# A change to a kernel

A Trainium2 kernel in raw Bass. Each change is traced through the code before it is run; then its result is given, and at the end why.

## The inputs

The reference program's inputs, by name, type and shape:

~~~text
L0_attn_hidden_states: float32 [2, 512, 512]
L0_attn_qkv_w: float32 [512, 1536]
L0_attn_qkv_b: float32 [1536]
L0_attn_out_w: float32 [512, 512]
L0_attn_out_b: float32 [512]
L0_ffn_W_gate: float32 [1376, 512]
L0_ffn_W_up: float32 [1376, 512]
L0_ffn_W_down: float32 [512, 1376]
L1_attn_Win: float32 [64, 512]
L1_attn_bin: float32 [64]
L1_attn_ln1_w: float32 [4, 64]
L1_attn_ln1_b: float32 [4, 64]
L1_attn_phz_re: float32 [4, 64]
L1_attn_phz_im: float32 [4, 64]
L1_attn_lc_re: float32 [4, 64]
L1_attn_lc_im: float32 [4, 64]
L1_attn_sc_lin: float32 [4, 64]
L1_attn_ln2_w: float32 [4, 64]
L1_attn_ln2_b: float32 [4, 64]
L1_attn_W1: float32 [4, 256, 64]
L1_attn_b1: float32 [4, 256]
L1_attn_W2: float32 [4, 64, 256]
L1_attn_b2: float32 [4, 64]
L1_attn_lnl_w: float32 [64]
L1_attn_lnl_b: float32 [64]
L1_attn_Wout: float32 [512, 64]
L1_attn_bout: float32 [512]
L1_ffn_w_gate: float32 [8, 170, 64]
L1_ffn_w_up: float32 [8, 170, 64]
L1_ffn_w_down: float32 [8, 64, 170]
~~~

## The kernel

This version passes the check below. Parts that the changes do not touch are left out, as marked.

~~~python
import numpy as np
import concourse.bass as bass
from concourse import mybir
f32 = mybir.dt.float32
f32r = mybir.dt.float32r
bf16 = mybir.dt.bfloat16
ALU = mybir.AluOpType
ACT = mybir.ActivationFunctionType
AX = mybir.AxisListType
P = 128
B, S, E, H = 2, 512, 512, 32
D = E // H
NT = S // P
KC = E // P
FC = 11
GROUPS = 8
ROWS = 48
HEAD_ROWS = ROWS + 2
PAIRS = 16
EPS = 1e-5
MASK_L, MASK_R = 652.0, -408.0
DEPTH, C1, F1 = 4, 64, 256
OCT, H8 = 8, 170
HID1 = OCT * H8
def oct_signs():
    s = np.zeros((8, 8, 8), np.float32)
    s[0, 0, 0] = 1.0
    for i in range(1, 8):
        s[0, i, i] = s[i, 0, i] = 1.0
        s[i, i, 0] = -1.0
    for a, b, c in [(1, 2, 3), (1, 4, 5), (1, 7, 6), (2, 4, 6), (2, 5, 7), (3, 4, 7), (3, 6, 5)]:
# ... lines 32 to 41 stand in the diff
U_DOWN, U_OUT = 34, 45
UNITS = U_OUT + KC
Q_UNIT, K_UNIT, V_UNIT = (0, 8, 12, 18), (1, 9, 13, 19), 2
FFN_UNIT = [6, 7, 10, 11, 14, 15, 16, 17] + list(range(20, 34))
IN_FRONT = 3 * KC
FILL = 6
TRIPLES = (U_DOWN - FILL) * KC
JOBS = U_DOWN - KC
QK_OF = {**{u: (0, c) for c, u in enumerate(Q_UNIT)}, **{u: (1, c) for c, u in enumerate(K_UNIT)}}
FFN_OF = {u: w for w, u in enumerate(FFN_UNIT)}
COPIED = [u for u in sorted(QK_OF) if u >= FILL]
def job(u):
# ... lines 54 to 64 stand in the diff
    return [FILL + k // KC for k in triples_in(s - 1) if k % KC == KC - 1]
def unit_slot(u):
    return triple_slot(KC * (u - FILL) + KC - 1) if u >= FILL else -1
def raw_in_slot(s):
    return [u for u in range(RAW_HEAD, U_DOWN + RAW) if max(0, unit_slot(min(u - 9, U_DOWN - 1)) + 1) == s]
def split_in_slot(s):
    return [u for u in range(FILL, U_DOWN + SPLIT) if (unit_slot(u - SPLIT) + 1 + (u >= U_DOWN) if u - SPLIT >= FILL else 0) == s]
def rest_in_slot(s):
    return [u for u in sorted(QK_OF) if u >= FILL and unit_slot(u) + 4 == s]
# ... lines 74 to 80 stand in the diff
def parted_in(s):
    early = {SCORE_SLOTS - 5: 0, SCORE_SLOTS - 3: 1}
    f = down_in(s + 2)
    return early.get(s, f if f is not None and f >= 2 else None)
# ... lines 85 to 101 stand in the diff
    at = {}
    for s in range(SLOTS):
        if ctx_in(s) is not None:
            at["ctx", ctx_in(s)] = len(at)
        if max_in(s) is not None:
            at["max", max_in(s)] = len(at)
        for kc in turns_in(s):
            at["xn", kc] = len(at)
        for kc in context_in(s):
            at["ctxf", kc] = len(at)
    return at
TURN = turn_order()
TURNS = len(TURN)
def turn_banks():
    banks = list(range(KC))
    for b in range(B):
        banks += [x % 2 if kind in ("xn", "ctxf") else 0 for kind, x in TURN]
    banks += [2 * (kc % 2) for kc in range(KC)]
    return [(k, banks[:n].count(k)) for n, k in enumerate(banks)]
TURN_BANK = turn_banks()
HI_BY_ACT = FILL + 3
RAW_HEAD = 12
RAW, SPLIT = 4, 5
# ... lines 125 to 131 stand in the diff
FLAT = OCT * H8 * C1 // P
HCOLS = FC * P
SIGN = oct_signs()
PRE, ENTRY = 4, [("norm", 5), ("prep", 2), ("rows", 3), ("turn", 0, 1), ("turn", 1, 1), ("turn", 2, 1), ("turn", 3, 2), ("proj", 2)]
LAYER = [("var", 0, 3), ("spread", 0, 2), ("scan", 0, 4), ("unturn", 0, 3), ("conv", 0, 2),
         ("var", 1, 3), ("spread", 1, 1), ("mlp", 1, 0, 1), ("mlp", 1, 1, 1), ("mlpout", 1, 2)]
MORE = {("unturn", 2), ("unturn", 4), ("var", 5)}
LAST = [("var", 2 * DEPTH, 3), ("spread", 2 * DEPTH, 2), ("last", 0, 2), ("last", 1, 2), ("last", 2, 2), ("last", 3, 0)]
def items1():
    out = []
    for b in range(B):
        out += [("hid", b, f, m, half) for f in range(FC) for m in range(2) for half in range(2)]
        out += [("down", b, pr, f) for pr in range(2) for f in range(FC)]
    return out
def steps1():
    items = items1()
    seq, n = [], 0
    def take(k):
        nonlocal n
        for _ in range(k):
# ... lines 152 to 168 left out
DOWN_HI = [unit_slot(U_DOWN - SPLIT + n) + 1 if n < SPLIT else min(SCORE_SLOTS - 3 + n, LAST_DOWN) for n in range(FC + KC)]
# ... lines 170 to 175 left out
def program(nc, A, out):
    at = [0]
    def sb(name, shape, dt, offset=None):
        size = int(np.prod(shape[1:])) * (2 if dt == bf16 else 4)
        if offset is None:
            offset = at[0]
            at[0] += (size + 31) // 32 * 32
        return nc.alloc_sbuf_tensor_at(name, shape, dt, offset=BASE + offset)
# ... lines 184 to 188 left out
    o_bias = at[0]
    rope_cos = sb("rope_cos", [P, S], f32)
    rope_sin = sb("rope_sin", [P, S], f32)
    at[0] += E * 4
# ... lines 193 to 197 left out
    b1v = sb("b1v", [P, 2 * DEPTH], f32)
    b1n = sb("b1n", [P, 2 * DEPTH], f32)
    b2c = sb("b2c", [P, DEPTH + 1], f32)
    b2sum = sb("b2sum", [P, DEPTH + 1], f32)
    win_mean = sb("win_mean", [P, KC], f32)
    lim_neg = sb("lim_neg", [P, 4], f32)
    w2_mean = sb("w2_mean", [P, 2 * DEPTH], f32)
    polar_v = sb("polar_v", [P, 10, 4], f32)
    decay = sb("decay", [P, 4], f32)
    abs_sums = sb("abs_sums", [P, 3], f32)
    theta = sb("theta", [P, 2, 3], f32)
    scales = sb("scales", [P, 4], f32)
    X = sb("X", [P, NT, E], f32)
    o_xn = at[0]
    xn_hi = sb("xn_hi", [P, KC, S], f32r)
    xn_lo = sb("xn_lo", [P, KC, S], f32r)
# ... lines 214 to 222 stand in the diff
    o_up = at[0]
    turned_rows = [sb(f"turned_rows{t}", [P, S], f32) for t in range(2)]
    rows_hi = [sb(f"rows_hi{t}", [P, S], f32r) for t in range(2)]
    rows_lo = [sb(f"rows_lo{t}", [P, S], f32r) for t in range(2)]
    o_q = at[0]
    q_st = [sb(f"q_st{n}", [P, 2, S], f32r) for n in range(3)]
    o_v = at[0]
    V = sb("V", [P, NT, H * 32], f32)
    o_ctx = at[0]
    ctx_rows = sb("ctx_rows", [P, NT, E], f32)
# ... lines 233 to 239 stand in the diff
    ctx_sums = sb("ctx_sums", [P, 512], f32)
    raw = [sb(f"raw{n}", [P, 512], f32) for n in range(RAW)]
    w_hi = [sb(f"w_hi{n}", [P, 512], f32r) for n in range(SPLIT)]
    w_lo = [sb(f"w_lo{n}", [P, 512], f32r) for n in range(SPLIT)]
    gate_tanh = sb("gate_tanh", [P, 512], f32)
    gate_silu = sb("gate_silu", [P, 512], f32)
    causal = sb("causal", [P, S], f32)
    row_max = sb("row_max", [P, 2, 8], f32)
    stat = sb("stat", [P, NT, 6], f32)
    mean_var = sb("mean_var", [P, NT, 2], f32)
    var_eps0 = sb("var_eps0", [P, NT], f32)
    rstd = sb("rstd", [P, NT], f32)
    rinv = sb("rinv", [P, 16], f32)
    assert BASE + at[0] <= nc.sbuf_usable_end, at[0]
    xn_first = sb("xn_first", [P, NT, E], f32, offset=o_h)
    xn_later = [sb(f"xn_later{b}", [P, NT, E], f32, offset=o_pt) for b in range(B)]
    x_next = sb("x_next", [P, NT, E], f32, offset=o_x)
    down_tanh = [sb(f"down_tanh{n}", [P, E], f32, offset=o_h + 2048 * n) for n in range(NT)]
    gate4 = [[sb(f"gate4{b}{n}", [P, E], f32, offset=o_pt + 10240 + 2048 * n) for n in range(NT)]
             for b in range(B)]
    hsh = [sb(f"hsh{n}", [P, S], f32r, offset=o_up + 4096 * n) for n in range(2)]
    hsl = [sb(f"hsl{n}", [P, S], f32r, offset=o_up + 4096 * n + 2048) for n in range(2)]
    ctx_hi = sb("ctx_hi", [P, KC, S], f32r, offset=o_v)
    ctx_lo = sb("ctx_lo", [P, KC, S], f32r, offset=o_v + 8192)
    tern_w = [sb(f"tern_w{w}", [P, FLAT], f32, offset=o_pt + 2720 * w) for w in range(3)]
    tern_over = [sb(f"tern_over{w}", [P, FLAT], f32, offset=o_pt + 2720 * (3 + w)) for w in range(3)]
    tern_pos = [sb(f"tern_pos{w}", [P, FLAT], f32r, offset=o_pt + 2720 * (6 + w)) for w in range(3)]
    tern_neg = [sb(f"tern_neg{w}", [P, FLAT], f32r, offset=o_pt + 2720 * (9 + w) if w < 2 else o_ctx) for w in range(3)]
    gate_w1 = sb("gate_w1", [P, KC, HCOLS], f32r, offset=o_qk)
    up_w1 = sb("up_w1", [P, KC, HCOLS], f32r, offset=o_up)
    down_w1 = sb("down_w1", [P, FC, E], f32r, offset=o_h)
    hidden1_T = sb("hidden1_T", [P, FC, S], f32, offset=o_pt)
    w1T = sb("w1T", [P, DEPTH, F1], f32, offset=o_pt + 22528)
    w2T = sb("w2T", [P, DEPTH, 2, C1], f32, offset=o_pt + 22528 + 4096)
    rotation = [sb(f"rotation{n}", [P, 2, S], f32, offset=(o_ctx, o_ctx + 4096, o_work + 18432)[n]) for n in range(3)]
    xm_hi = sb("xm_hi", [P, KC, S], f32r, offset=o_v)
    xm_lo = sb("xm_lo", [P, KC, S], f32r, offset=o_v + 8192)
# ... lines 277 to 281 left out
    wk = [sb(f"wk{n}", [P, S], f32, offset=o_work + 2048 * n) for n in range(9)]
    centre_s = sb("centre_s", [P, DEPTH, P], f32, offset=o_work + 22528)
    t1 = [sb(f"t1_{n}", [P, S], f32, offset=(o_work + 24576, o_qk + 22528)[n]) for n in range(2)]
# ... lines 285 to 300 left out
    def bank(name):
        return nc.alloc_psum_tensor(name, [P, 512], f32)[:, :]
    score_ps = nc.alloc_psum_tensor("score_ps", [P, 2, 512], f32)
    scoreT_ps = nc.alloc_psum_tensor("scoreT_ps", [P, 2, 512], f32)
# ... lines 305 to 307 left out
    turn_ps = [one_turn_ps, proj_ps[0], scoreT_ps[:, 1, :], ctx_ps]
    first_ps = [score_ps[:, 0, :], score_ps[:, 1, :]]
    down_ps = [score_ps[:, 1, :], scoreT_ps[:, 0, :], scoreT_ps[:, 1, :], score_ps[:, 0, :]]
    V_BANKS = [scoreT_ps[:, 0, :], scoreT_ps[:, 1, :], ctx_ps, one_turn_ps]
    out_ps = [proj_ps[1], ctx_ps, proj_ps[0], one_turn_ps]
    OUT_TILES = (3, 0, 1, 2)
    hid1_ps = [scoreT_ps[:, 0, :], proj_ps[1], proj_ps[0], ctx_ps]
    down1_ps = [[proj_ps[0], ctx_ps], [scoreT_ps[:, 0, :], proj_ps[1]]]
    chain_ps, entry_ps, spread_ps, small_ps = score_ps[:, 0, :], score_ps[:, 1, :], one_turn_ps, scoreT_ps[:, 1, :]
# ... lines 317 to 355 left out
    cols_set = sem("cols_set")
    score_done = sem("score_done")
    part_ready = sem("part_ready")
# ... lines 359 to 361 left out
    scoreT_done = sem("scoreT_done")
    probs_ready = sem("probs_ready")
    probs_masked = sem("probs_masked")
    pv_done = sem("pv_done")
# ... lines 366 to 379 left out
    tern_a = sem("tern_a")
    wp_ready = sem("wp_ready")
    tern_ready = sem("tern_ready")
# ... lines 383 to 435 left out
    rows_d = [[nc.dram_tensor(f"rows{t}{b}", (KC, 8, HEAD_ROWS, S), f32, kind="Internal").ap() for t in range(2)] for b in range(B)]
    arr_d = [nc.dram_tensor(f"arranged{w}", shape, f32, kind="Internal").ap() for w, shape in
             enumerate(((E, HCOLS), (E, HCOLS), (HCOLS, E)))]
# ... lines 439 to 462 left out
    def unit_free(n):
        b, u = divmod(n, UNITS)
# ... lines 465 to 478 left out
    def copied(b, key):
        return turn_released(use(b, key))
    def turn_released(n):
        k, before = TURN_BANK[n]
# ... lines 483 to 495 left out
    def job_released(b, n):
# ... lines 497 to 499 left out
        return proj_free, (JOBS - len(COPIED)) * b + sum(k not in copied_jobs for k in range(n + 1))
    with nc.Block() as block:
        @block.sync
        def _(sp):
            for t in range(NT):
                sp.dma_start(X[:, t, :], x_dram[0, t]).then_inc(x_in[t], 16)
                if t == NT - 1:
                    sp.dma_start(ident[:, :], A["ident"]).then_inc(ident_in, 16)
            copies = list(ARRANGE)
            def load(b, u):
                n = b * UNITS + u
                if n >= 2 * UNITS:
                    return
                if n >= RAW:
                    sp.wait_ge(unit_ready, n - RAW + 1)
                sp.dma_start(raw[n % RAW][:, :], w_dram[n % UNITS]).then_inc(raw_in[n % RAW], 16)
            def write_rows(b, u):
                t, c = QK_OF[u]
                r = rope_job(b, u)
                sp.wait_ge(rows_hi_ready, r + 1)
                for x in ((0, 2), (0, 1))[t]:
                    sp.dma_start(written(b, t, c, x), F32(rows_hi[t][:, :])).then_inc(rows_stored, 16)
                sp.wait_ge(rows_lo_ready, r + 1)
                sp.dma_start(written(b, t, c, (1, 2)[t]), F32(rows_lo[t][:, :])).then_inc(rows_stored, 16)
            def read_rows(b, g):
                n = GROUPS * b + g
                c, h = g // 2, 4 * (g % 2)
                sp.wait_ge(rows_stored, 96 * (KC * b + c + 1))
# ... lines 528 to 534 stand in the diff
                                     rows_d[b][t][c][h + hh:h + 4:2].rearrange("p r s -> r p s")).then_inc(stack_in[n % 3], 16)
            def write_edges(b):
                for t in range(2):
                    sp.dma_start(rows_d[b][t][:, :, 0:2, :], A["edges"][t]).then_inc(edges_in, 16)
            for b in range(B):
                for u in range(RAW if b else 0, RAW_HEAD):
                    load(b, u)
                    if b == 0 and u == 1:
                        for dst, src in ((qk_bias[:, :], A["qk_bias"]), (rope_cos[:, :], A["rope"][0]), (rope_sin[:, :], A["rope"][1])):
                            sp.dma_start(dst, src).then_inc(rope_in, 16)
                    if b == 0 and u == RAW - 1:
                        for dst, src in ((causal[:, :], A["causal"]), (v_bias[:, :], A["v_bias"]),
                                         (out_bias[:, :], outb_d.partition_broadcast(P))):
                            sp.dma_start(dst, src).then_inc(const_in, 16)
                        for w in range(3):
                            sp.dma_start(tern_w[w][:, :], A["tern_w"][w]).then_inc(wc_in, 16)
                        for dst, src in ((centre_m[:, :], A["centre"]), (seq_mean[:, :], A["seq_mean"]), (vec[:, :], A["vec"]),
                                         (b1v[:, :], A["b1v"])):
                            sp.dma_start(dst, src).then_inc(small_in, 16)
                    if b == 0 and u == RAW:
                        write_edges(0)
                    if u == 9:
                        write_rows(b, Q_UNIT[0])
                        write_rows(b, K_UNIT[0])
                read_rows(b, 0)
                for s in range(SCORE_SLOTS + 1):
# ... lines 561 to 564 left out
                    for x, u in enumerate(raw_in_slot(s)):
                        load(b, u)
                        if b == 0 and s == 0 and 1 <= x <= 3:
                            sp.wait_ge(wp_ready, x)
                            for half, src in enumerate((tern_pos[x - 1], tern_neg[x - 1])):
                                sp.dma_start(tern_d[x - 1][half].rearrange("(p n) -> p n", p=P), F32(src[:, :])).then_inc(tern_stored, 16)
                    if b == 0 and s == 3:
                        write_edges(1)
                    for x in range(copies_in(b, s)):
                        if b == 0 and len(copies) == len(ARRANGE):
                            sp.wait_ge(tern_stored, 96)
                        sp.dma_start(*copies.pop(0)).then_inc(arranged, 16)
                    if b == 1 and s in X_OUT:
                        if s == X_OUT[0]:
                            sp.wait_ge(combined, 2 * NT)
                        sp.dma_start(x2_d[0, X_OUT.index(s)], X[:, X_OUT.index(s), :]).then_inc(x2_stored, 16)
                    if b == 1 and s in X_BACK:
                        if s == X_BACK[0]:
                            sp.wait_ge(x2_stored, 16 * NT)
                        sp.dma_start(X[:, X_BACK.index(s), :], x_dram[1, X_BACK.index(s)]).then_inc(x_in[X_BACK.index(s)], 16)
# ... lines 585 to 587 left out
            sp.wait_ge(arranged, 16 * len(ARRANGE))
            sp.wait_ge(out_used, KC * B)
            sp.dma_start(winR[:, :, :], A["win"]).then_inc(win_in, 16)
            sp.dma_start(w1rows[:, :, :, :], A["w1rows"]).then_inc(beta_in, 16)
            sp.dma_start(beta_rows[:, :, :], A["ln2_b"].partition_broadcast(P)).then_inc(beta_in, 16)
            sp.wait_ge(combined, 2 * NT * B)
            down_rows = arr_d[W_DOWN].rearrange("(c p) e -> p c e", p=P)
            sp.dma_start(F32(down_w1[:, :TD_PART, :]), down_rows[:, :TD_PART, :]).then_inc(td_in[0], 16)
            sp.dma_start(F32(down_w1[:, TD_PART:, :]), down_rows[:, TD_PART:, :]).then_inc(td_in[1], 16)
            for t in range(B * NT - 1):
                b, i = divmod(t, NT)
                sp.wait_ge(fin, t + 1)
                sp.dma_start(out[b, i], X2[b][:, i, :]).then_inc(out_stored, 16)
            sp.wait_ge(fin, B * NT)
            sp.dma_start(out[B - 1, NT - 1][:, HALVES[0]], X2[B - 1][:, NT - 1, HALVES[0]]).then_inc(out_stored, 16)
            sp.wait_ge(out_stored, 16 * (B * NT + 1))
        @block.gpsimd
        def _(pool):
            nc.gpsimd.memset(half[:, :], -0.5).then_inc(ones_set, 1)
            nc.gpsimd.memset(V[:, :, :], 1.0).then_inc(ones_set, 1)
            def split(n):
                if not hi_by_act(n):
                    pool.wait_ge(raw_in[n % RAW], 16 * (n // RAW + 1))
                    if n >= SPLIT:
                        pool.wait_ge(*unit_free(n - SPLIT))
                    nc.gpsimd.tensor_scalar(w_hi[n % SPLIT][:, :], raw[n % RAW][:, :], 1.0, 0.0, ALU.mult, ALU.add).then_inc(hi_done, 1)
                pool.wait_ge(hi_done, n + 1)
                nc.gpsimd.tensor_tensor(w_lo[n % SPLIT][:, :], raw[n % RAW][:, :], F32(w_hi[n % SPLIT][:, :]),
                                        ALU.subtract).then_inc(unit_ready, 1)
            def rope_lo(b, u):
                t, r = QK_OF[u][0], rope_job(b, u)
                pool.wait_ge(rows_hi_ready, r + 1)
                if r >= 2:
# ... lines 621 to 627 stand in the diff
                    b0, j0 = divmod(PAIRS * b + j - 2, PAIRS)
                    pool.wait_ge(turned, use(b0, ("max", j0)) + 1)
                maxima = row_max[:, j % 2, :].rearrange("p (t h) -> p t h", t=NT)
                hi, lo = (max_cols[:, j % 2, :, x:34:32] for x in range(2))
                nc.gpsimd.tensor_scalar(hi, maxima, 1.0, 0.0, ALU.mult, ALU.add).then_inc(max_hi, 1)
# ... lines 633 to 647 stand in the diff
                pool.wait_ge(small_in, 64)
                re, im = vec[:, V_RE:V_RE + 4], vec[:, V_IM:V_IM + 4]
                steps = [0]
                def step(ins):
                    steps[0] += 1
                    ins.then_inc(ph_step, 1)
                    pool.wait_ge(ph_step, steps[0])
                t = [polar_v[:, n, :] for n in range(10)]
                step(nc.gpsimd.tensor_tensor(t[0], re, re, mult))
                step(nc.gpsimd.tensor_tensor(t[1], im, im, mult))
                step(nc.gpsimd.tensor_tensor(t[0], t[0], t[1], add))
                step(nc.gpsimd.tensor_scalar(t[1], t[0], 1e-37, 1e38, ALU.max, ALU.min))
                step(nc.gpsimd.tensor_tensor(t[2], t[1], half[:, 0:4], ALU.pow))
                step(nc.gpsimd.tensor_tensor(t[3], t[1], t[2], mult))
                step(nc.gpsimd.tensor_tensor(t[3], t[3], t[2], mult))
                step(nc.gpsimd.tensor_scalar(t[3], t[3], -0.5, 1.5, mult, add))
# ... lines 664 to 684 left out
            for b in range(B):
                u0 = UNITS * b
                for u in range(FILL):
# ... lines 688 to 690 left out
                    if b == 0 and u == 1:
                        nc.gpsimd.memset(F32(max_cols[:, :, :, :]), 0.0).then_inc(cols_set, 1)
# ... lines 693 to 696 left out
                rope_lo(b, K_UNIT[0])
                for s in range(SCORE_SLOTS + 2):
# ... lines 699 to 704 left out
                    if s and prob_in(s - 1):
# ... lines 706 to 719 left out
            def table_double(l, e):
                m, T = 1 << e, rotation[l % 3]
                base = l * (1 + 4 * 9) + 1 + 4 * e
                pool.wait_ge(tab_step, base)
                nc.gpsimd.tensor_scalar(tab_a[:, :, 0:m], T[:, :, 0:m], T[:, 0, m - 1:m], 1.0, mult, mult).then_inc(tab_step, 1)
                nc.gpsimd.tensor_scalar(tab_b[:, :, 0:m], T[:, :, 0:m], T[:, 1, m - 1:m], 1.0, mult, mult).then_inc(tab_step, 1)
                pool.wait_ge(tab_step, base + 2)
# ... lines 727 to 747 left out
            for step in STEPS1:
                if step[0] != "item":
                    chain = step[0]
                if step[0] == "item":
                    _, n, it = step
                    nxt = items1()[n + AHEAD] if n + AHEAD < len(items1()) else None
                    if nxt and nxt[0] == "down":
                        _, b, pr, f = nxt
# ... lines 756 to 769 left out
        @block.tensor
        def _(pe):
            def turn(b, key, blocks):
# ... lines 773 to 775 left out
                for c, src in enumerate(blocks):
# ... lines 777 to 780 left out
                nc.tensor.matmul(acc, ll, rh, start=False, stop=False)
                return nc.tensor.matmul(acc, lh, rl, start=False, stop=last)
            def unit(b, u):
                n = UNITS * b + u
                return w_hi[n % SPLIT], w_lo[n % SPLIT]
            def max_turn(b, j):
                pe.wait_ge(max_ready, PAIRS * b + j + 1)
                if PAIRS * b + j == 0:
                    pe.wait_ge(ident_rounded, 1)
                n = use(b, ("max", j))
                if TURN_BANK[n][1]:
                    pe.wait_ge(turn_done(n), TURN_BANK[n][1])
                for qt in range(NT):
                    m = nc.tensor.matmul(turn_bank(n)[0:34, qt * P:(qt + 1) * P], max_cols[:, j % 2, qt, :], ident_r[:, :], start=True, stop=True)
                m.then_inc(turned, 1)
            def stacks(b, j, hh):
# ... lines 797 to 813 stand in the diff
            def norm_turn(k, chunks=range(KC)):
                pe.wait_ge(xn_ready, NT * (k + 1))
                for kc in chunks:
                    n = norm_use(k, kc)
                    if TURN_BANK[n][1]:
                        pe.wait_ge(turn_done(n), TURN_BANK[n][1])
                    for t in range(NT):
                        m = nc.tensor.transpose(turn_bank(n)[:, t * P:(t + 1) * P], NORM[k][1][:, t, kc * P:(kc + 1) * P], ident[:, :])
                    m.then_inc(turned, 1)
            def job_part(b, u, kc):
                if kc == 0:
                    pe.wait_ge(unit_ready, UNITS * b + u + 1)
                    if job(u) >= 2:
                        pe.wait_ge(*job_released(b, job(u) - 2))
                    elif b:
                        pe.wait_ge(gate4_ready, NT * (b - 1) + job(u) + 1)
# ... lines 830 to 834 left out
            def fill(b, s):
# ... lines 836 to 847 left out
            for b in range(B):
                for u in (Q_UNIT[0], K_UNIT[0]):
# ... lines 850 to 856 left out
                    pe.wait_ge(asum_ready, 3)
                    nc.tensor.matmul(proj_ps[1][:, 0:3], V[:, 0, 0:P], abs_sums[:, :], start=True, stop=True).then_inc(tot_ready, 1)
                else:
                    pe.wait_ge(combined, 2 * NT * (b - 1) + NT)
                for kc in range(KC):
                    pe.wait_ge(unit_ready, UNITS * b + V_UNIT + kc + 1)
                    wh, wl = unit(b, V_UNIT + kc)
                    for i in range(NT):
                        c = slice(i * P, (i + 1) * P)
                        m = passes(V_BANKS[i], xn_hi[:, kc, c], xn_lo[:, kc, c], wh[:, :], wl[:, :], kc == 0, kc == KC - 1)
                        if kc == KC - 1:
                            m.then_inc(v_done, 1)
                    if kc < KC - 1:
                        m.then_inc(v_used, 1)
                if b == 0:
                    pe.wait_ge(theta_ready, 2)
# ... lines 873 to 895 stand in the diff
                    if context_in(s):
                        for kc in context_in(s):
                            turn(b, ("ctxf", kc), [ctx_rows[:, t, kc * P:(kc + 1) * P] for t in range(NT)])
                    if down_in(s) is not None:
                        f = down_in(s)
                        pe.wait_ge(hs_ready, FC * b + f + 1)
                        pe.wait_ge(unit_ready, UNITS * b + U_DOWN + f + 1)
                        if f == 0:
                            pe.wait_ge(probs_ready, TASKS * (b + 1))
                        wh, wl = unit(b, U_DOWN + f)
                        for t in range(NT):
                            c = slice(t * P, (t + 1) * P)
                            m = passes(down_ps[t], hsh[f % 2][:, c], hsl[f % 2][:, c], wh[:, :], wl[:, :], f == 0, f == FC - 1)
                        m.then_inc(down_used, 1)
                    if ctx_in(s) is not None:
                        g = ctx_in(s)
                        pe.wait_ge(ctx_copied, GROUPS * b + g + 1)
# ... lines 913 to 928 stand in the diff
                    if turns_in(s):
                        pe.wait_ge(*job_released(b, JOBS - 1))
                        norm_turn(b + 1, turns_in(s))
                for kc in range(KC):
                    pe.wait_ge(*copied(b, ("ctxf", kc)))
                    pe.wait_ge(unit_ready, UNITS * b + U_OUT + kc + 1)
                    wh, wl = unit(b, U_OUT + kc)
                    for x, i in enumerate(OUT_TILES):
                        if kc == 0 and x == 2:
                            pe.wait_ge(*copied(b, ("ctxf", KC - 2)))
                            pe.wait_ge(*copied(b, ("ctxf", KC - 1)))
                        c = slice(i * P, (i + 1) * P)
                        m = passes(out_ps[x], ctx_hi[:, kc, c], ctx_lo[:, kc, c], wh[:, :], wl[:, :], kc == 0, kc == KC - 1)
                        if x == NT - 1:
                            m.then_inc(out_used, 1)
# ... lines 944 to 1070 left out
        @block.scalar
        def _(act):
# ... lines 1073 to 1075 left out
            def max_out(b, j):
                n, g = use(b, ("max", j)), GROUPS * b + j // 2
                act.wait_ge(turned, n + 1)
                for hh in range(2):
                    m = nc.scalar.activation(q_st[g % 3][64 * hh:64 * hh + 2, j % 2, :], turn_bank(n)[32 * hh:32 * hh + 2, :], ACT.Copy)
# ... lines 1081 to 1098 left out
            def magnitudes():
                act.wait_ge(wc_in, 48)
                for w in range(3):
                    nc.scalar.activation(tern_over[w][:, :], tern_w[w][:, :], ACT.Abs, accum_out=abs_sums[:, w:w + 1]).then_inc(asum_ready, 1)
# ... lines 1103 to 1111 left out
            def ffn_tanh(b, u):
                w = FFN_OF[u]
                if w % 2 == 0:
# ... lines 1115 to 1118 left out
                    nc.scalar.activation(gate_tanh[:, :], proj_ps[job(u) % 2][:, :], ACT.Tanh, scale=0.5).then_inc(tanh_ready, 1)
# ... lines 1120 to 1125 left out
            for b in range(B):
                for u in range(5 if b else RAW, FILL):
                    split_hi(UNITS * b + u)
                rope_hi(b, Q_UNIT[0])
                split_hi(UNITS * b + FILL)
                rope_hi(b, K_UNIT[0])
                for u in range(FILL + 1, HI_BY_ACT):
                    split_hi(UNITS * b + u)
                act.wait_ge(ones_set, 2 + b)
                for i in range(NT):
                    act.wait_ge(v_done, NT * b + i + 1)
                    nc.scalar.activation(V[:, i, :].rearrange("p (h c) -> p h c", c=32)[:, :, 0:D],
                                         V_BANKS[i].rearrange("p (h d) -> p h d", d=D), ACT.Copy).then_inc(v_written, 1)
                if b == 0:
                    for w in range(3):
                        act.wait_ge(tern_ready, w + 1)
# ... lines 1142 to 1157 stand in the diff
                        if g:
                            act.wait_ge(turned, use(b, ("ctx", g - 1)) + 1)
                        nc.scalar.activation(ctx_sums[:, :], ctx_ps[:, :], ACT.Copy).then_inc(ctx_copied, 1)
                    for u in units_after(s):
                        if u in FFN_OF:
                            ffn_tanh(b, u)
                        else:
                            rope_copy(b, u)
                    for u in units_after(s - 2):
                        if u in QK_OF:
                            rope_hi(b, u)
                    if max_in(s) is not None:
                        max_out(b, max_in(s))
                    if parted_in(s) is not None:
                        f = parted_in(s)
                        if f == 0:
# ... lines 1174 to 1181 left out
                    if s == TASKS:
# ... lines 1183 to 1187 left out
                    if b == B - 1 and s == SCORE_SLOTS:
                        act.wait_ge(scoreT_done, TASKS * (b + 1))
# ... lines 1190 to 1206 left out
                for i in OUT_TILES:
                    nc.scalar.activation(down_tanh[i][:, :], down_ps[i], ACT.Tanh, scale=0.25).then_inc(down_tanh_ready, 1)
# ... lines 1209 to 1214 left out
            for step in STEPS1:
                kind = step[0]
                if kind == "item":
                    _, n, it = step
                    if it[0] == "hid" and it[3] == 0 and it[4] == 1:
                        _, b, f, _, _ = it
# ... lines 1221 to 1224 left out
                        nc.scalar.activation(t1[f % 2][:, :], hid1_ps[2 * n1 % 4], ACT.Silu, scale=scales[:, 0:1]).then_inc(silu1_made, 1)
                    nxt = items1()[n + AHEAD] if n + AHEAD < len(items1()) else None
                    if nxt and nxt[0] == "down":
                        _, b, pr, f = nxt
# ... lines 1229 to 1233 left out
                    if it[0] == "down" and it[3] == FC - 1:
                        _, b, pr, f = it
# ... lines 1236 to 1241 left out
                        for t in range(2):
                            if final:
                                act.wait_ge(tiles_done, t + 1)
                            if final and t:
                                for half in HALVES:
                                    nc.scalar.activation(gate1[b][:, 2 * pr + t, half], down1_ps[(pr + b) % 2][t][:, half], ACT.Silu,
                                                         scale=scales[:, 1:2]).then_inc(gate1_ready, 1)
                                continue
                            nc.scalar.activation(gate1[b][:, 2 * pr + t, :], down1_ps[(pr + b) % 2][t], ACT.Silu, scale=scales[:, 1:2]).then_inc(gate1_ready, 1)
# ... lines 1251 to 1259 left out
                elif kind == "spread" and step[1] % 2 == 0 and step[1] < 2 * DEPTH:
                    q = step[1]
                    l = q // 2
                    act.wait_ge(unit_made, q + 1)
                    nc.scalar.activation(act_rows[:, :], unit_rows[:, :], ACT.Silu, bias=vec[:, V_LN1 + 4 + l:V_LN1 + 5 + l],
                                         scale=vec[:, V_LN1 + l:V_LN1 + l + 1]).then_inc(silu_made, 1)
                elif kind == "mlp":
                    q, fc = step[1:]
                    l = q // 2
                    for b in range(B):
                        n = 4 * l + 2 * fc + b
                        act.wait_ge(mlp_done, n + 1)
                        c = 2 * l + fc
                        nc.scalar.activation(mlp_silu[2 * fc + b][:, :], mlp_ps[n % 4], ACT.Silu, bias=b1n[:, c:c + 1]).then_inc(mlp_silu_made, 1)
            act.wait_ge(fin, B * NT + 1)
            act.dma_start(out[B - 1, NT - 1][:, HALVES[1]], X2[B - 1][:, NT - 1, HALVES[1]]).then_inc(out_stored, 16)
        @block.vector
        def _(dve):
# ... lines 1278 to 1293 stand in the diff
                    dve.wait_ge(xb_in, 16 * k)
                if k:
                    dve.wait_ge(xn_ready, NT * k)
                for t in range(NT):
                    nc.vector.bn_stats(stat[:, t, :], NORM[k][0][:, t, :]).then_inc(stats, 1)
                for t in range(NT):
                    dve.wait_ge(stats, NT * k + t + 1)
                    nc.vector.bn_aggr(mean_var[:, t, :], stat[:, t, :]).then_inc(mv_ready, 1)
            def first_stats(t):
                dve.wait_ge(x_in[t], 16)
                nc.vector.bn_stats(stat[:, t, :], X[:, t, :]).then_inc(stats, 1)
                dve.wait_ge(stats, t + 1)
                nc.vector.bn_aggr(mean_var[:, t, :], stat[:, t, :]).then_inc(mv_ready, 1)
            def first_rows(t):
                dve.wait_ge(mv_ready, t + 1)
                dve.wait_ge(rstd_ready, t // 2 + 1)
# ... lines 1310 to 1361 left out
            def first_ropes(b):
                for u in (Q_UNIT[0], K_UNIT[0]):
# ... lines 1364 to 1372 left out
            for b in range(B):
# ... lines 1374 to 1392 left out
                for s in range(SLOTS):
                    if score_in(s):
                        row_maxima(b, s)
                    if ctx_in(s) is not None:
# ... lines 1397 to 1400 left out
                        if g:
                            dve.wait_ge(*copied(b, ("ctx", g - 1)))
# ... lines 1403 to 1405 left out
                        dve.wait_ge(rinv_ready, GROUPS * b + g + 1)
# ... lines 1407 to 1436 left out
                for x, i in enumerate(OUT_TILES):
# ... lines 1438 to 1441 left out
                for x, i in enumerate(OUT_TILES):
# ... lines 1443 to 1445 left out
                for x, i in enumerate(OUT_TILES):
# ... lines 1447 to 1450 left out
                for x, i in enumerate(OUT_TILES):
# ... lines 1452 to 1455 left out
                for x, i in enumerate(OUT_TILES):
# ... lines 1457 to 1501 left out
            def finish(t):
                b, i = divmod(t, NT)
# ... lines 1504 to 1510 left out
            def finish_halves():
                b, i, t = B - 1, NT - 1, B * NT - 1
                dve.wait_ge(last_kept, B * NT)
                for x, half in enumerate(HALVES):
# ... lines 1515 to 1518 left out
            for step in STEPS1:
                kind = step[0]
                if kind == "item":
                    _, n, it = step
                    if it[0] == "hid" and it[3] == 1 and it[4] == 1:
                        _, b, f, _, _ = it
# ... lines 1525 to 1556 left out
                elif kind == "scan":
                    l = step[1] // 2
                    C, Sn = rotation[l % 3][:, 0, :], rotation[l % 3][:, 1, :]
                    r = decay[:, l:l + 1].broadcast_to([P, S])
# ... lines 1561 to 1592 left out
def constants():
    half = D // 2
    inv_freq = (1.0 / np.float32(10000.0) ** (np.arange(half, dtype=np.float32) / np.float32(half))).astype(np.float32)
    ang = (np.arange(S, dtype=np.float32)[:, None] * inv_freq[None, :]).astype(np.float32)
    cos, sin = np.cos(ang).astype(np.float32), np.sin(ang).astype(np.float32)
    rope = np.stack([np.repeat(np.concatenate([cos, cos], 1).T, 8, 0), np.repeat(np.concatenate([sin, -sin], 1).T, 8, 0)])
    edges = np.zeros((2, KC, 8, 2, S), np.float32)
# ... lines 1600 to 1609 left out
def layout(inputs):
# ... lines 1611 to 1614 left out
    for t, place in enumerate((Q_UNIT, K_UNIT)):
        for c, u in enumerate(place):
# ... lines 1617 to 1620 left out
    for m, name in enumerate(("L0_ffn_W_gate", "L0_ffn_W_up")):
# ... lines 1622 to 1655 left out
def kernel(**inputs):
# ... lines 1657 to 1664 left out
    return r.results[0]["out"].reshape(B, S, E)
~~~

## The check

Each version is built for the chip and then run in the instruction-level simulator with its race detector on. The run must end, and the outputs must be finite and agree with the reference within bounds. A version can fail by a data race, a semaphore race, a deadlock, NaN or inf, wrong values, a read of memory that it has not written, or a refusal by the build. The simulator fills memory that was never written with NaN and refuses most reads of bytes that still belong to an earlier tile.

## Change 1, to the kernel above

~~~diff
--- before.py
+++ after.py
@@ -32,10 +32,10 @@
         for x, y, z in ((a, b, c), (b, c, a), (c, a, b)):
             s[x, y, z], s[y, x, z] = 1.0, -1.0
     return np.array([[s[i ^ k, i, k] for k in range(8)] for i in range(8)], np.float32)
-A_TILES = [[(3, 0)], [(2, 0), (0, 384)], [(1, 0)]]
-B_TILES = [[(0, 0)], [(1, 0), (3, 384)], [(2, 0)]]
-WIDTH = (512, 512, 256)
-TASKS = 3 * PAIRS
+A_TILES = [[(0, 3, 0)], [(0, 2, 0), (0, 0, 384)], [(0, 1, 0), (1, 1, 256)], [(1, 3, 0)], [(1, 2, 0), (1, 0, 384)]]
+B_TILES = [[(0, 0, 0)], [(0, 1, 0), (0, 3, 384)], [(0, 2, 0), (1, 2, 256)], [(1, 0, 0)], [(1, 1, 0), (1, 3, 384)]]
+PARTS = 5
+TASKS = PARTS * GROUPS
 LAG = 5
 SCORE_SLOTS = TASKS + LAG
 SLOTS = SCORE_SLOTS + FC + 1
@@ -54,11 +54,14 @@
     return u if u < V_UNIT else u - KC
 LAST_DOWN = SCORE_SLOTS + FC
 NORM_STATS, NORM_ROWS, NORM_TURN = SCORE_SLOTS + 3, SCORE_SLOTS + 5, SCORE_SLOTS + 7
-def t_col(hh, kt):
-    x = (0, 1, 2, 1)[kt]
-    return sum(2 * w for w in WIDTH[:x]) + WIDTH[x] * hh + (384 if kt == 3 else 0)
+def block_at(i, kt):
+    return next((x, c) for x, blocks in enumerate(B_TILES) for i0, kt0, c in blocks if (i0, kt0) == (i, kt))
 def triple_slot(k):
-    return max(-1, (k - IN_FRONT) * SCORE_SLOTS // (TRIPLES - IN_FRONT))
+    room = [290 - 43 * (s < TASKS) - 33 * (s >= LAG) - 71 * (s >= 11) for s in range(SCORE_SLOTS)]
+    if k < IN_FRONT:
+        return -1
+    part = (k - IN_FRONT) * sum(room)
+    return next(s for s in range(SCORE_SLOTS) if part < (TRIPLES - IN_FRONT) * sum(room[:s + 1]))
 def triples_in(s):
     return [k for k in range(TRIPLES) if triple_slot(k) == s]
 def units_after(s):
@@ -74,7 +77,7 @@
 def written_in(s):
     return [u for u in sorted(QK_OF) if u >= FILL and unit_slot(u) + 5 == s]
 def read_in(s):
-    return next((g for g in range(1, GROUPS) if (1 if g == 1 else max(6 * g - 6, unit_slot(K_UNIT[g // 2]) + 7)) == s), None)
+    return next((g for g in range(1, GROUPS) if (1 if g == 1 else max(PARTS * g - 5, unit_slot(K_UNIT[g // 2]) + 7)) == s), None)
 def down_in(s):
     f = s - (SCORE_SLOTS + 1)
     return f if 0 <= f < FC else None
@@ -85,17 +88,18 @@
 def context_in(s):
     return {LAST_DOWN - 1: (0, 1), LAST_DOWN: (2, 3)}.get(s, ())
 def score_in(s):
-    return divmod(s, 3) if s < TASKS else None
+    return divmod(s, PARTS) if s < TASKS else None
 def prob_in(s):
-    return divmod(s - LAG, 3) if 0 <= s - LAG < TASKS else None
+    return divmod(s - LAG, PARTS) if 0 <= s - LAG < TASKS else None
 def max_in(s):
-    j = s // 3 - 1
-    return j if s % 3 == 0 and 0 <= j < PAIRS else None
+    g, x = divmod(s, PARTS)
+    j = {3: 2 * g, 0: 2 * g - 1}.get(x, -1)
+    return j if 0 <= j < PAIRS else None
 def pv_in(s):
-    g, kt = divmod(s - 12, 6)
-    return (g, kt) if s >= 12 and g < GROUPS and kt <= NT else None
+    g, kt = divmod(s - 11, PARTS)
+    return (g, kt) if s >= 11 and g < GROUPS and kt <= NT else None
 def ctx_in(s):
-    return (s - 17) // 6 if s >= 17 and (s - 17) % 6 == 0 and (s - 17) // 6 < GROUPS else None
+    return (s - 16) // PARTS if s >= 16 and (s - 16) % PARTS == 0 and (s - 16) // PARTS < GROUPS else None
 def turns_in(s):
     return {NORM_TURN: (0, 1), NORM_TURN + 1: (2, 3)}.get(s, ())
 def turn_order():
@@ -125,7 +129,7 @@
 WARM = 10
 COPIES = (50, 49)
 def copies_in(b, s):
-    at = [9 + 43 * n // COPIES[b] for n in range(COPIES[b])]
+    at = [9 + 36 * n // COPIES[b] for n in range(COPIES[b])]
     return at.count(s)
 X_OUT, X_BACK = (24, 25, 26, 27), (32, 33, 34, 35)
 W_GATE, W_UP, W_DOWN = range(3)
@@ -214,9 +218,7 @@
     o_qk = at[0]
     k_st = [sb(f"k_st{n}", [P, 2, S], f32r) for n in range(3)]
     o_pt0 = at[0]
-    at[0] += 10240
-    max_cols = sb("max_cols", [P, 2, NT, 34], f32r)
-    at[0] = o_qk + 24576
+    at[0] += 12288
     o_x = at[0]
     by_cos = [sb(f"by_cos{t}", [P, S], f32) for t in range(2)]
     by_sin = [sb(f"by_sin{t}", [P, S], f32) for t in range(2)]
@@ -233,7 +235,10 @@
     o_tab = at[0]
     at[0] += 4096
     o_pt = at[0]
-    probs_T = [sb("probs_T0", [P, 2560], f32, offset=o_pt0)] + [sb(f"probs_T{n}", [P, 2560], f32) for n in range(1, 4)]
+    probs_T = [[sb(f"probs_T{n}{x}", [P, 2, 512], f32, offset=o_pt0 + 4096 * x if n == 0 and x < 3 else o_pt + 4096 * (PARTS * n + x - 3))
+                for x in range(PARTS)] for n in range(2)]
+    at[0] += 30720
+    max_cols = sb("max_cols", [P, 2, NT, 34], f32r)
     o_h = at[0]
     hidden_T = sb("hidden_T", [P, FC, S], f32)
     o_work = at[0]
@@ -528,7 +533,7 @@
                 if g == 0:
                     sp.wait_ge(edges_in, 32 * (b + 1))
                 if n >= 3:
-                    sp.wait_ge(scoreT_done, 6 * (n - 2))
+                    sp.wait_ge(scoreT_done, PARTS * (n - 2))
                 for t, stack in enumerate((q_st, k_st)):
                     for hh in range(2):
                         sp.dma_start(F32(stack[n % 3][64 * hh:64 * hh + HEAD_ROWS, :, :]),
@@ -621,7 +626,7 @@
                     pool.wait_ge(rows_stored, 96 * (r // 2))
                 nc.gpsimd.tensor_tensor(rows_lo[t][:, :], turned_rows[t][:, :], F32(rows_hi[t][:, :]), ALU.subtract).then_inc(rows_lo_ready, 1)
             def join_maxima(b, j):
-                pool.wait_ge(part_ready, TASKS * b + 3 * j + 3)
+                pool.wait_ge(part_ready, TASKS * b + PARTS * (j // 2) + (3, 5)[j % 2])
                 if PAIRS * b + j == 0:
                     pool.wait_ge(cols_set, 1)
                 if PAIRS * b + j >= 2:
@@ -633,15 +638,12 @@
                 pool.wait_ge(max_hi, PAIRS * b + j + 1)
                 nc.gpsimd.tensor_tensor(lo, maxima, F32(hi), ALU.subtract).then_inc(max_ready, 1)
             def keep_causal(b, s):
-                j, x = prob_in(s)
-                w = WIDTH[x]
-                c = t_col(0, x)
-                p = probs_T[(PAIRS * b + j) % 4][:, c:c + 2 * w]
-                halves = p.rearrange("p (h c) -> p h c", h=2)
+                g, x = prob_in(s)
                 pool.wait_ge(probs_ready, TASKS * b + s - LAG + 1)
-                for _, c in B_TILES[x]:
-                    m = nc.gpsimd.affine_select(out=halves[:, :, c:c + P], in_=halves[:, :, c:c + P], pattern=[[0, 2], [1, P]],
-                                                compare_op=ALU.is_ge, fill=0.0, base=0, channel_multiplier=-1)
+                for _, _, c in B_TILES[x]:
+                    block = probs_T[g % 2][x][:, :, c:c + P]
+                    m = nc.gpsimd.affine_select(out=block, in_=block, pattern=[[0, 2], [1, P]], compare_op=ALU.is_ge, fill=0.0,
+                                                base=0, channel_multiplier=-1)
                 m.then_inc(probs_masked, 1)
             def polar():
                 mult, add, sub = ALU.mult, ALU.add, ALU.subtract
@@ -797,17 +799,17 @@
                 n = (GROUPS * b + j // 2) % 3
                 rows = slice(64 * hh, 64 * hh + HEAD_ROWS)
                 return q_st[n][rows, j % 2, :], k_st[n][rows, j % 2, :]
-            def scores(b, j, x):
-                for part, (qt, c) in enumerate(A_TILES[x]):
+            def scores(b, g, x):
+                for part, (i, qt, c) in enumerate(A_TILES[x]):
                     for hh in range(2):
-                        q, k = stacks(b, j, hh)
+                        q, k = stacks(b, 2 * g + i, hh)
                         m = nc.tensor.matmul(score_ps[:, hh, c:c + (qt + 1) * P], q[:, qt * P:(qt + 1) * P], k[:, 0:(qt + 1) * P],
                                              start=part == 0, stop=True, skip_group_check=part > 0)
                 m.then_inc(score_done, 1)
-            def scores_T(b, j, x):
-                for part, (kt, c) in enumerate(B_TILES[x]):
+            def scores_T(b, g, x):
+                for part, (i, kt, c) in enumerate(B_TILES[x]):
                     for hh in range(2):
-                        q, k = stacks(b, j, hh)
+                        q, k = stacks(b, 2 * g + i, hh)
                         m = nc.tensor.matmul(scoreT_ps[:, hh, c:c + S - kt * P], k[:, kt * P:(kt + 1) * P], q[:, kt * P:],
                                              start=part == 0, stop=True, skip_group_check=part > 0)
                 m.then_inc(scoreT_done, 1)
@@ -873,23 +875,23 @@
                 fill(b, -1)
                 for s in range(SLOTS):
                     if score_in(s):
-                        j, x = score_in(s)
+                        g, x = score_in(s)
                         if s == 0:
                             pe.wait_ge(v_written, NT * (b + 1))
                             pe.wait_ge(*job_released(b, 1))
-                        if s % 6 == 0:
-                            n = GROUPS * b + j // 2
+                        if x == 0:
+                            n = GROUPS * b + g
                             pe.wait_ge(stack_in[n % 3], 64 * (n // 3 + 1))
                         if s:
                             pe.wait_ge(part_ready, TASKS * b + s)
-                        scores(b, j, x)
+                        scores(b, g, x)
                     if prob_in(s):
-                        j, x = prob_in(s)
-                        if x == 0:
-                            pe.wait_ge(*copied(b, ("max", j)))
+                        g, x = prob_in(s)
+                        if x in (0, 2):
+                            pe.wait_ge(*copied(b, ("max", 2 * g + x // 2)))
                         if s > LAG:
                             pe.wait_ge(probs_ready, TASKS * b + s - LAG)
-                        scores_T(b, j, x)
+                        scores_T(b, g, x)
                     fill(b, s)
                     if max_in(s) is not None:
                         max_turn(b, max_in(s))
@@ -913,16 +915,15 @@
                         turn(b, ("ctx", g), [ctx_sums[:, t * P:(t + 1) * P] for t in range(NT)])
                     if pv_in(s) and pv_in(s)[1] < NT:
                         g, kt = pv_in(s)
-                        gp = PAIRS * b + 2 * g
                         if kt == 0:
-                            pe.wait_ge(probs_masked, TASKS * b + 6 * g + 6)
+                            pe.wait_ge(probs_masked, TASKS * b + PARTS * (g + 1))
                             pe.wait_ge(v_written, NT * (b + 1))
                             if GROUPS * b + g:
                                 pe.wait_ge(ctx_copied, GROUPS * b + g)
                         for h in range(4):
-                            c = t_col(h % 2, kt)
+                            x, c = block_at(h // 2, kt)
                             m = nc.tensor.matmul(ctx_ps[32 * h:32 * h + 32, kt * P:S], V[:, kt, (4 * g + h) * 32:(4 * g + h + 1) * 32],
-                                                 probs_T[(gp + h // 2) % 4][:, c:c + S - kt * P], start=kt == 0, stop=kt == NT - 1,
+                                                 probs_T[g % 2][x][:, h % 2, c:c + S - kt * P], start=kt == 0, stop=kt == NT - 1,
                                                  skip_group_check=True)
                         if kt == NT - 1:
                             m.then_inc(pv_done, 1)
@@ -1142,16 +1143,14 @@
                         nc.scalar.activation(tern_pos[w][:, :], F32(tern_neg[w][:, :]), ACT.Copy, scale=-1.0).then_inc(wp_ready, 1)
                 for s in range(SLOTS):
                     if prob_in(s):
-                        j, x = prob_in(s)
-                        gp = PAIRS * b + j
-                        if x == 0 and gp >= 4:
-                            act.wait_ge(pv_done, (gp - 4) // 2 + 1)
-                        if x == 0 and j == 0:
+                        g, x = prob_in(s)
+                        n = GROUPS * b + g
+                        if x == 0 and n >= 2:
+                            act.wait_ge(pv_done, n - 1)
+                        if x == 0 and g == 0:
                             act.wait_ge(*((combined, 2 * NT * b) if b else (tern_stored, 96)))
                         act.wait_ge(scoreT_done, TASKS * b + s - LAG + 1)
-                        w, c = WIDTH[x], t_col(0, x)
-                        nc.scalar.activation(probs_T[gp % 4][:, c:c + 2 * w].rearrange("p (h c) -> p h c", h=2), scoreT_ps[:, :, 0:w], ACT.Exp,
-                                             scale=0.25).then_inc(probs_ready, 1)
+                        nc.scalar.activation(probs_T[g % 2][x][:, :, :], scoreT_ps[:, :, :], ACT.Exp, scale=0.25).then_inc(probs_ready, 1)
                     if pv_in(s) and pv_in(s)[1] == NT:
                         g = pv_in(s)[0]
                         act.wait_ge(pv_done, GROUPS * b + g + 1)
@@ -1278,16 +1277,17 @@
             def minus_hi(n, dst, hi):
                 nc.vector.tensor_tensor(dst, turn_bank(n)[:, :], F32(hi), ALU.subtract).then_inc(turn_done(n), 1)
             def row_maxima(b, s):
-                j, x = score_in(s)
+                g, x = score_in(s)
                 dve.wait_ge(score_done, TASKS * b + s + 1)
-                if x == 0 and PAIRS * b + j >= 2:
+                j = 2 * g + x // 2
+                if x in (0, 2) and PAIRS * b + j >= 2:
                     dve.wait_ge(max_ready, PAIRS * b + j - 1)
-                for qt, c in A_TILES[x]:
+                for i, qt, c in A_TILES[x]:
                     w = (qt + 1) * P
                     for hh in range(2):
                         block = score_ps[:, hh, c:c + w]
                         m = nc.vector.tensor_tensor_reduce(out=block, in0=block, in1=causal[:, S - w:], scale=1.0, scalar=-3e38, op0=ALU.add,
-                                                           op1=ALU.max, accum_out=row_max[:, j % 2, 2 * qt + hh:2 * qt + hh + 1])
+                                                           op1=ALU.max, accum_out=row_max[:, i, 2 * qt + hh:2 * qt + hh + 1])
                 m.then_inc(part_ready, 1)
             def norm_stats(k):
                 if k in (1, 2):
~~~

### Trace

1. Hunks in order.
 - Tile lists become triples (pair, tile, column) with PARTS = 5 and TASKS = 40.
 - `t_col` gives way to `block_at`; `triple_slot` is weighted by `room`.
 - `read_in`, `score_in`, `prob_in`, `max_in`, `pv_in`, `ctx_in` and `copies_in` are restated.
 - In SBUF `max_cols` moves behind the `o_pt` block, and `probs_T` becomes 2 x 5 tiles of 4096 bytes.
 - The `scoreT_done` wait and the `part_ready` target change.
 - `keep_causal`, `scores`, `scores_T`, the PE slot body, the pv matmuls, the Exp and `row_maxima` follow the new shape.

2. Do the tiles cover everything? A widths are (qt+1)*128: 512; 384+128; 256+256; 512; 384+128. Each pair has qt 0 to 3 once. B widths are 512-128kt and give the same sums, so every part fills 512 columns of both banks. `block_at(0,3)` = (1,384), `block_at(1,2)` = (2,256), `block_at(1,3)` = (4,384), matching B_TILES. The Exp over `scoreT_ps[:, :, :]` therefore reads only written columns.

3. Does the second block in part 2 accumulate on old data? `start=part == 0` clears a bank's bits; the Trainium skill's PSUM page says a later matmul without that flag overwrites where the bit is clear. Columns 256 to 511 are untouched by part 0, so they are overwritten. Pair 1 uses the same rows 64*hh and bank hh as pair 0, so one bank never gets two row tiles. No fault here.

4. SBUF layout. `o_qk` + 12288 (`k_st`) + 12288 = 24576, the old end, so `o_x` stays. Buffer 0: x=0..2 at `o_pt0` +0, 4096, 8192, ending at 12288; x=3,4 at `o_pt` +0, 4096. Buffer 1: 4096*(2+x), 8192 to 28672. All disjoint and below the reserved 30720. `max_cols` is 2*4*34*4 = 1088 bytes at `o_pt`+30720. FLAT = 680, so the tern tiles end at 2720*11 = 29920; `w2T` ends at 28672; `gate4` at 18432. None reaches `max_cols`. Growth is 1088 bytes; the total cannot be formed because allocation lines 184 to 188 and 193 to 197 are left out.

5. Aliases over time: does `xn_later` (`o_pt`, 8192) now hit live probabilities? Those bytes hold group 6's x=3,4. pv for g=6 kt=3 is slot 11+30+3 = 44; NORM_ROWS is 50. DVE's `ctx_in` for g=6 falls in slot 46, and that data comes from ctx 6, hence after `pv_done`. `gate4` lies over group 7's bytes, read by slot 49. Entry into each batch is held by `x == 0 and g == 0`: `tern_stored` 96 or `combined`. `raw_in_slot(0)` must supply x=1..3 for those stores: units 6, 7, 8 have k = 3, 7, 11 < 12, so u = 12..17, six entries. Closed as far as printed; the guards of the normalisation rows are in left-out lines.

6. Probabilities ring. `if x == 0 and n >= 2: act.wait_ge(pv_done, n - 1)`: n=2 waits for group 0; n=8 (b=1) for groups 0 to 6, and buffer 0 was last group 6. Group g writes in slots 5g+5 to 5g+9; pv of g-2 ends at slot 11+5(g-2)+3 = 5g+4, earlier on PE. No cycle. Pool masks the last part one slot later, 5g+10; pv waits `PARTS * (g + 1)` at 5g+11. g=0: 5, g=7: 40, batch 1 adds 40.

7. Maxima. Pair 2g ends in part 2, so `(3, 5)[j % 2]` gives 5g+3; pair 2g+1 gives 5g+5. Does part 2 overwrite `row_max[:, 1]` before Pool read it? It has j = 2g+1 and waits `max_ready` >= 16b+2g, so pair 2g-1 is joined. Part 0 waits 16b+2g-1, so pair 2g-2 is joined. Pool's join of 2g-1 needs `part_ready` 5g, set in slot 5g-1: no circle.

8. `max_in`: x=3 gives 2g, x=0 gives 2g-1; slots 3, 5, 8, 10, ..., 38, 40, sixteen in all. `scores_T` part 0 (slot 5g+5) waits max 2g (turn slot 5g+3). Part 2 (slot 5g+7), the first to touch pair 1, waits max 2g+1 (slot 5g+5). `max_out` overwrites q rows 0 and 1 only after `turned`, which follows all that pair's scores through `part_ready`.

9. Turn order. `turn_order` puts ctx before max within a slot while PE issues max first; would they meet? ctx slots are 16+5g, remainder 1; max slots have remainder 0 or 3. Never. Slot 51 holds ctx 7, 52 and 53 the norm turns, 55 and 56 the context turns, so `use` counts agree with PE order.

10. Context bank. Group g is copied in slot 15+5g, turned in 16+5g; pv of g+1 kt=0 in the same slot 16+5g waits `ctx_copied` g+1. ACT's copy waits for the turn of g-1, slot 11+5g. Orders hold. At the end, g=7 runs SCORE_SLOTS+1 to +4, copy +5, turn +6, so in slot 46 PE runs down f=0, which needs `probs_ready` 40 from slot 44, then the turn of ctx 6. f=2 is parted by ACT afterwards.

11. `triple_slot`: rooms 247 x5, 214 x6, 143 x29, 186 x5, sum 7596. Each triple costs 75.96. k=111 costs 7520 < 7596, slot 44; `next` always finds one. K units: 9 (k=15) 228, slot 0; 13 (k=31) 1443 < 1449, slot 5; 19 (k=55) 3266, slot 16.
 - `read_in`: g=1..7 at 1, 7, 10, 15, 20, 25, 30, all distinct and before 5g except g=1, also early (slot 1 for 5). Rows are written at unit slot+5, before the read at +7.
 - Refill waits `scoreT_done` 5(n-2), group n-3 finished, slot 5g-6 against the read at 5g-5.

12. Is PE's fill starved? At most 3.25 triples a slot, while a whole unit of four lies between unit u-2 ending and u starting, so its release sits no later than the same ACT slot, after `scores_T` already issued. Pool's range(47) contains the last split of `split_in_slot`, u=38 at 44+1+1 = 46, needed in slot 50. Copies end at 9+35 = 44, inside SP's range(46).

13. Operands. `affine_select` works on SBUF [128,2,128], legal for GpSimd. The pv operand is `probs_T[..][:, h % 2, c:c+width]`, f32 as before, filled by Exp up to 512 columns. Each pv of kt=0 starts a whole 512-column quadrant of `ctx_ps`.

14. Weighing. Every restated count agrees with its producer and no wait points forward. Remaining doubts are 1088 bytes of unseen space margin and Pool and DVE slot bodies not printed. The riskiest new access is part 2's write of `row_max[:, 1]`, closed by `if x in (0, 2) and PAIRS * b + j >= 2` with its `max_ready` wait. The forecast is a pass.

Verdict before the run: it passes the check (chance of passing: 85 in 100).

### Result

The version passed the check.

## Why change 1 passed

A near version failed with a data race:

~~~text
RaceCondition: Single-core race (core 0)
WRITE(tern_neg1_161) without proper synchronization with prior op WRITE(max_cols_103) which is Pool instruction #14, but this WRITE is only synchronized with Pool instructions through #13.
Prior Instruction I-765 :  PL Memset out=[dt.float32@max_cols_103_set:[[272, 128], [1, 272]]] mode=Const constant=0  update:S[cols_set]++1
[cut]
~~~

From that version to this one:

~~~diff
--- before.py
+++ after.py
@@ -58,5 +58,9 @@
     return next((x, c) for x, blocks in enumerate(B_TILES) for i0, kt0, c in blocks if (i0, kt0) == (i, kt))
 def triple_slot(k):
-    return max(-1, (k - IN_FRONT) * SCORE_SLOTS // (TRIPLES - IN_FRONT))
+    room = [290 - 43 * (s < TASKS) - 33 * (s >= LAG) - 71 * (s >= 11) for s in range(SCORE_SLOTS)]
+    if k < IN_FRONT:
+        return -1
+    part = (k - IN_FRONT) * sum(room)
+    return next(s for s in range(SCORE_SLOTS) if part < (TRIPLES - IN_FRONT) * sum(room[:s + 1]))
 def triples_in(s):
     return [k for k in range(TRIPLES) if triple_slot(k) == s]
@@ -234,7 +238,6 @@
     probs_T = [[sb(f"probs_T{n}{x}", [P, 2, 512], f32, offset=o_pt0 + 4096 * x if n == 0 and x < 3 else o_pt + 4096 * (PARTS * n + x - 3))
                 for x in range(PARTS)] for n in range(2)]
-    at[0] += 28672
+    at[0] += 30720
     max_cols = sb("max_cols", [P, 2, NT, 34], f32r)
-    at[0] = o_pt + 30720
     o_h = at[0]
     hidden_T = sb("hidden_T", [P, FC, S], f32)
~~~

The place where the near version broke is the new home of `max_cols`. It used to sit in the gap after `o_pt0` (`at[0] += 10240`, then `at[0] = o_qk + 24576`), away from every tile based at `o_pt`. The five-part `probs_T` takes that gap, so `max_cols` goes into the `o_pt` region, where `tern_w`, `tern_over`, `tern_pos` and the first two `tern_neg` tiles also lie at 2720-byte steps (`tern_neg[2]` is at `o_ctx`).

`tern_neg[1]` covers 2720 * 10 = 27200 up to 29920. The near version had `at[0] += 28672`, the end of `probs_T`, so `max_cols` (2 * 4 * 34 * 4 = 1088 bytes) filled 28672 to 29760, wholly inside it. Its message names that pair: the write of `tern_neg1_161` was ordered only through Pool instruction #13, and the memset of `max_cols_103`, I-765, is #14. The memset increments `cols_set`; the printed wait on that semaphore is in `join_maxima`, which does nothing for the ternary writes.

Here `at[0] += 30720` starts `max_cols` 800 bytes past 29920, so the pair shares no byte and needs no order. The deciding rule, from the message and the code's offsets, is that two writes to shared bytes must be ordered. The instruction that writes `tern_neg[1]` is not printed.

The trace in hindsight. The forecast was right. Step 4 decided it: "the tern tiles end at 2720*11 = 29920", tested against `max_cols` at 30720, is the fact that removes the reported overlap. The two versions also differ in `triple_slot`, but that moves work between slots and no byte range, so it cannot part the two tiles. Recounted against the code, one figure is false: step 12 says "At most 3.25 triples a slot", which is the average rate of the widest slots (247 / 75.96). Slot 0 holds four triples (k = 12 to 15), and so does slot 3 (k = 22 to 25). Its conclusion stands from slot 0 on, because the last triple of unit u-2 and the first of unit u are five apart and such a slot holds at most four. Step 14 ranks the `row_max[:, 1]` write as riskiest; its wait does hold, but the near run broke on the layout.

Step 5 leaves the normalisation guards to left-out lines, and step 12 reasons about `fill`, whose body is left out. The result settles for the simulator the doubts of step 14: the 1088 bytes fit, and the unprinted Pool and DVE bodies work with the new schedule. A chip was not run.

To carry over. When a buffer moves into a region that other tensors alias by explicit offset, add up the byte range of every alias there, including those used only during start-up, and compare them with the new range; the end of the main tenant alone is not enough.
